# A change to a kernel

A Trainium2 kernel in raw Bass. Each change is traced through the code before it is run; then its result is given, and at the end why.

## The inputs

From the reference program:

~~~python
kernel_name = 'mk_metaformer_d4_conv_nchw128_r2_08458f'
~~~

The reference program's inputs, by name, type and shape:

~~~text
x: float32 [4, 64, 128, 128]
L0_conv_qkv_w: float32 [192, 64]
L0_conv_proj_w: float32 [64, 64]
L0_conv_proj_b: float32 [64]
L0_conv_bias_table: float32 [225, 4]
L0_ffn_gate_w: float32 [32, 64]
L0_ffn_gate_b: float32 [32]
L0_ffn_weight1: float32 [32, 65, 256]
L0_ffn_weight2: float32 [32, 257, 64]
L1_conv_gamma: float32 [64]
L1_conv_beta: float32 [64]
L1_conv_w_lbp: float32 [64, 64, 3, 3]
L1_conv_w_1x1: float32 [64, 64, 1, 1]
L1_conv_b_1x1: float32 [64]
L1_ffn_router_w: float32 [64, 8]
L1_ffn_router_b: float32 [8]
L1_ffn_expert_w: float32 [8, 64, 64]
L1_ffn_expert_b: float32 [8, 64]
L2_conv_kernel_td: float32 [64, 1, 9, 64]
L2_conv_kernel_dt: float32 [64, 1, 9, 64]
L2_conv_kernel_lr: float32 [64, 1, 9, 64]
L2_conv_kernel_rl: float32 [64, 1, 9, 64]
L2_ffn_gate_w: float32 [32, 64]
L2_ffn_gate_b: float32 [32]
L2_ffn_weight1: float32 [32, 65, 256]
L2_ffn_weight2: float32 [32, 257, 64]
L3_conv_w_d: float32 [4, 64, 1, 1, 1]
L3_conv_w_u: float32 [4, 64, 1, 3, 3]
L3_conv_w_r: float32 [4, 64, 1, 3, 3]
L3_conv_w_l: float32 [4, 64, 1, 3, 3]
L3_conv_bn_d: float32 [4, 4, 64]
L3_conv_bn_u: float32 [4, 4, 64]
L3_conv_bn_r: float32 [4, 4, 64]
L3_conv_bn_l: float32 [4, 4, 64]
L3_ffn_router_w: float32 [64, 8]
L3_ffn_router_b: float32 [8]
L3_ffn_expert_w: float32 [8, 64, 64]
L3_ffn_expert_b: float32 [8, 64]
~~~

## The kernel

This version passes the check below. Parts that the changes do not touch are left out, as marked.

~~~python
import numpy as np
import concourse.bass as bass
from concourse import mybir
from contextlib import ExitStack
FP32 = mybir.dt.float32
ALU = mybir.AluOpType
ACT = mybir.ActivationFunctionType
AX = mybir.AxisListType
B, C, H, W = 4, 64, 128, 128
S = H * W
class Link:
    def __init__(self, eng, sem):
        self.eng, self.sem, self.base, self.n = eng, sem, 0, 0
# ... lines 14 to 29 left out
class Arena:
# ... lines 31 to 36 left out
    def sb(self, name, shape, dt=FP32):
        return self.ctx.enter_context(self.nc.sbuf_tensor(f"{self.stage}_{name}", shape, dt))
    def ps(self, name, shape, dt=FP32):
        return self.ctx.enter_context(self.nc.psum_tensor(f"{self.stage}_{name}", shape, dt))
    def sem(self, name):
        self.sems.append(self.nc.alloc_semaphore(name=f"{self.stage}_{name}"))
        return self.sems[-1]
def eye(pool, link, m):
    link(pool.memset(m, 0.0))
    link(pool.affine_select(out=m, in_=m, compare_op=ALU.not_equal, fill=1.0, base=0,
                            pattern=[[-1, 128]], channel_multiplier=1))
# ... lines 48 to 69 left out
def stage_window_attention(nc, x, qkv_w, proj_w, proj_b, bias_table, tok):
    WS, NH, SHIFT = 8, 4, 4
    STEP = 4
    NSTEP = W // WS // STEP
    T = STEP * WS * WS
    STRIPS = H // WS
    NX = 4
    SCALE = float(C // NH) ** -0.5
    EPS = 1e-6
    with ExitStack() as ctx:
# ... lines 80 to 96 left out
        bias = a.sb("bias", [128, 2, 2, NH, 64])
        cut = a.sb("cut", [128, 3, 64])
        xs = a.sb("xs", [128, NX, 8, 128])
# ... lines 100 to 102 left out
        qs = a.sb("qs", [128, STEP, 2, 64])
        ks = a.sb("ks", [128, NH, T])
        vs = a.sb("vs", [128, NSTEP, STEP, 128])
# ... lines 106 to 126 left out
        x_in = [a.sem(f"x_in{i}") for i in range(NX)]
# ... lines 128 to 185 left out
        def _(sp):
# ... lines 187 to 200 left out
            def load(bp, i, n, k):
                sp.wait_ge(x1_ready, n + 1)
                for half, r in enumerate(halves(i)):
                    src = x[bass.ds(2 * bp, 2), :, bass.ds(r, 4), :].rearrange("g c h w -> (g c) h w")
# ... lines 205 to 362 left out
        def _(act):
            act.wait_ge(w_turned, 1)
            act.activation(w_cols[:, :, :].rearrange("p m c -> p (m c)"), pL[:, :], ACT.Copy).then_inc(w_ready, 1)
            def save_qk(s, j):
                act.wait_ge(qkv_ready, s + 2)
                act.wait_ge(scores_ready, s + 1)
                for g in range(2):
                    act.activation(qs[:, :, g, :], pQK[:, 0, :].rearrange("p (w q) -> p w q", q=64), ACT.Copy,
                                   scale=gmask[:, g:g + 1])
# ... lines 372 to 386 left out
            def save_proj(u, j, n, par):
# ... lines 388 to 390 left out
                cols = yr[:, par, :, 4 * 8 * j:4 * 8 * j + 32].rearrange("p r (w c) -> p w r c", c=WS)
                act.activation(cols, pO[:, 1, :].rearrange("p (w r c) -> p w r c", w=STEP, r=WS), ACT.Identity,
                               bias=pb[:, 0:1]).then_inc(yr_ready, 1)
# ... lines 394 to 397 left out
            def log(m, half):
                rows = slice(4 * half, 4 * half + 4)
                act.wait_ge(var_ready, 2 * m + half + 1)
                act.activation(sq[:, rows, :].rearrange("p r c -> p (r c)"), pL[:, :], ACT.Ln,
                               bias=eps[:, 0:1]).then_inc(log_ready, 1)
# ... lines 403 to 564 left out
def stage_choice_ffn(nc, stage, tok, gate_w, gate_b, weight1, weight2):
    E, K, HID = 32, 8, 256
    TS = 8
    TILE = 128 * TS
# ... lines 569 to 571 left out
    with ExitStack() as ctx:
# ... lines 573 to 585 left out
        xs = a.sb("xs", [128, B, TS, C])
# ... lines 587 to 592 left out
        at = a.sb("at", [128, K], U32)
# ... lines 594 to 600 left out
        rows = a.sb("rows", [128, K, C])
# ... lines 602 to 620 left out
        pC = a.ps("pC", [128, 512])
# ... lines 622 to 631 left out
        x_in = [a.sem(f"x_in{i}") for i in range(B)]
# ... lines 633 to 648 left out
        rows_in = a.sem("rows_in")
# ... lines 650 to 723 left out
        def _(dve):
# ... lines 725 to 740 left out
            def scale(t, b, n):
# ... lines 742 to 794 left out
        def _(act):
# ... lines 796 to 809 left out
            def save_logits(t, b, n):
# ... lines 811 to 814 left out
                for m in range(2):
                    act.activation(out[:, m, :, :], pG[m][:, :].rearrange("q (j p) -> q j p", p=128), ACT.Identity,
                                   bias=gb[:, 0:1]).then_inc(logits_saved, 1)
# ... lines 818 to 836 left out
        def _(pe):
# ... lines 838 to 846 left out
            def turn(t, b, n):
# ... lines 848 to 887 left out
            for j in range(K):
# ... lines 889 to 892 left out
                for k in range(j, K):
                    m = same_before[:, j % 2, :] if k == j else same[:, j % 2, k, :]
                    ins = pe.matmul(pB[:, k:k + 1], m, ones[:, 0:1], start=(j == 0 and k == 0), stop=(k == j),
                                    skip_group_check=True)
                ins.then_inc(summed, 1)
def stage_conv_bn(nc, tok, gamma, beta, w_lbp, w_1x1, b_1x1):
    TS = 8
    TILE = 128 * TS
    R, P2 = TILE // W, W // 2
# ... lines 902 to 904 left out
    with ExitStack() as ctx:
        a = Arena(nc, ctx, "cb")
        ident = a.sb("ident", [128, 128])
        halves = a.sb("halves", [128, 128])
        ones = a.sb("ones", [1, 128])
        brow = a.sb("brow", [1, 2, C])
        bias = a.sb("bias", [128, 1, 2, C])
# ... lines 912 to 920 left out
        xs = a.sb("xs", [128, B, TS, C])
# ... lines 922 to 931 left out
        pC = [a.ps(f"pC{i}", [128, 512]) for i in range(2)]
# ... lines 933 to 941 left out
        x_in = [a.sem(f"x_in{i}") for i in range(B)]
# ... lines 943 to 960 left out
        conv_ready = a.sem("conv_ready")
# ... lines 962 to 968 left out
        def over_strips(eng, body, link=None, per=0):
# ... lines 970 to 986 left out
        def _(sp):
# ... lines 988 to 990 left out
            for p in range(2):
                part = slice(64 * p, 64 * p + 64)
# ... lines 993 to 1062 left out
        def _(dve):
# ... lines 1064 to 1075 left out
            for m, pi, po, tap in parity_blocks(3, 1):
                rows, cols = slice(64 * pi, 64 * pi + 64), slice(64 * po, 64 * po + 64)
# ... lines 1078 to 1088 left out
            def scale(t, b, n):
# ... lines 1090 to 1114 left out
            def add_relu(b, i, n, par):
                dve.wait_ge(conv_ready, n + 3)
                dve.wait_ge(mixed, n + 1)
                dve.scalar_tensor_tensor(y[:, par, :, :].rearrange("p r w -> p (r w)"), pC[par][:, :], 0.0,
                                         u_flat(b, i), ALU.max, ALU.add).then_inc(y_ready, 1)
            def u_flat(b, i):
                return u[:, :, :, :].rearrange("p b r w -> p (b r w)")[:, bass.ds((b * H + i * R) * P2, R * P2)]
            def add_rest(n, par):
# ... lines 1123 to 1125 left out
                dve.tensor_tensor(h[:, par, :, :].rearrange("p t c -> p (t c)"),
                                  xs[:, par, :, :].rearrange("p t c -> p (t c)"), pY[par][:, :], ALU.add).then_inc(sum_ready, 1)
# ... lines 1128 to 1132 left out
        def _(act):
# ... lines 1134 to 1138 left out
            def root(t, b, n):
                s = st[:, b, 1, :]
                act.wait_ge(var_ready, n + 3)
                act.activation(s, s, ACT.Sqrt, bias=eps[:, 0:1], scale=1.0 / C).then_inc(std_ready, 1)
            def save(t, b, n):
                act.wait_ge(h_turned, n + 5)
                dst = u[:, b, bass.ds(t * R, R), :].rearrange("q r (a j) -> q j r a", j=TS // 2)
# ... lines 1146 to 1149 left out
            act.activation(mv[:, 4:5], pC[1][:, 0:1], ACT.Sqrt, bias=eps[:, 1:2]).then_inc(bn_std, 1)
            act.wait_ge(bn_ready, 1)
            def normalise(b, i, n, par, top, bottom):
                act.wait_ge(conv_ready, n + 1)
# ... lines 1154 to 1159 left out
                src = u[:, b, bass.ds(i * R + r0 - 1, r1 - r0), :]
# ... lines 1161 to 1170 left out
        def _(pe):
# ... lines 1172 to 1177 left out
            pe.transpose(pC[0][:, 0:128], w1_rows[:, :], ident[:, :]).then_inc(w_turned, 1)
# ... lines 1179 to 1183 left out
            pe.sem_inc(conv_ready, 1)
            def turn(t, b, n):
# ... lines 1186 to 1192 left out
            for k in range(2):
                pe.wait_ge(mean_in, k + 1)
                pe.matmul(pC[k][:, 0:1], halves[:, :], mv[:, k:k + 1], start=True, stop=True).then_inc(mean_out, 1)
            def convolve(n, par):
# ... lines 1197 to 1202 left out
                ins.then_inc(conv_ready, 1)
# ... lines 1204 to 1229 left out
def stage_top2_ffn(nc, stage, tok, router_w, router_b, expert_w, expert_b, gate_rows, rows=None, image=None):
    E = 8
    TS = 8
    J = 2 * TS
    TILE = 128 * TS
# ... lines 1235 to 1237 left out
    XR = 6
    HR = 3
    with ExitStack() as ctx:
# ... lines 1241 to 1247 left out
        xs = a.sb("xs", [128, XR, 2, TS, C] if rows is None else [128, TS, C])
# ... lines 1249 to 1278 left out
        x_in = [a.sem(f"x_in{i}") for i in range(XR if rows is None else 1)]
# ... lines 1280 to 1305 left out
        def over_beats(eng, body, link=None, per=0):
# ... lines 1307 to 1318 left out
        def tokens(m):
            return tok[m * 2 * TILE:(m + 1) * 2 * TILE, :].rearrange("(a p j) c -> p a (j c)", a=2, j=TS)
# ... lines 1321 to 1332 left out
        def _(sp):
# ... lines 1334 to 1342 left out
            def load(m):
                since(sp, out_ready, 2 * (m - XR) + 2)
                sp.dma_start(xs[:, m % XR, :, :, :].rearrange("p a j c -> p a (j c)"),
                             tokens(m)).then_inc(x_in[m % XR], 16)
            def load_columns(t):
                since(sp, joined, t)
                sp.dma_start(xs[:, :, :].rearrange("p t c -> p (t c)"), tokens_of_columns(t)).then_inc(x_in[0], 16)
# ... lines 1350 to 1353 left out
            def spread_gates(m, i):
                sp.wait_ge(g_out[m % 2], 16 * (m // 2 + 1))
                for q in range(4):
                    since(sp, mixed, 8 * (m - 1) + 4 * i + q + 1)
                    src = gate_rows[m, 2 * q:2 * q + 2, 1024 * i:1024 * i + 1024]
                    sp.dma_start(z[:, i, q, :], src.partition_broadcast(C)).then_inc(g_in[i][q], 16)
            def store(m):
                if rows is None:
                    sp.wait_ge(y_ready, 2 * m + 2)
                    sp.dma_start(tokens(m), y[:, m % 2, :, :, :].rearrange("p a j c -> p a (j c)")).then_inc(stored[m % 2], 16)
                elif (m + 1) * J % W == 0:
                    b = m * J // W
                    sp.wait_ge(y_ready, 2 * m + 2)
                    for cs in (slice(16 * i, 16 * i + 16) for i in range(4)):
                        dst = image[b:b + 1, cs, :, :].rearrange("a c (r s) w -> s r (a c) w", s=2)
                        for s in range(2):
                            src = rows[H // 2 * s:H // 2 * (s + 1), cs, b:b + 1, :].rearrange("p c a w -> p c (a w)")
                            sp.dma_start(dst[s], src).then_inc(stored[0], 16)
# ... lines 1372 to 1404 left out
        def _(pool):
# ... lines 1406 to 1411 left out
            if rows is not None:
                def join(m):
                    for i in range(2):
                        pool.wait_ge(x_in[0], 32 * m.n + 16 * i + 16)
                        pool.tensor_tensor(x_of(m, i), x_of(m, i), xs[:, :, :], ALU.add).then_inc(joined, 1)
                over_beats(pool, join)
        @block.vector
        def _(dve):
# ... lines 1420 to 1427 left out
            def stats(m):
                if rows is None:
                    dve.wait_ge(x_in[m.k], m.q * 16 + 16)
# ... lines 1431 to 1441 left out
                dve.tensor_tensor(var, var, rest, ALU.add).then_inc(var_ready, 1)
# ... lines 1443 to 1501 left out
        def _(act):
            act.wait_ge(const_ready, 1)
            def root(m):
                act.wait_ge(var_ready, m.n + 1)
                act.activation(mom[:, 2, :], mom[:, 2, :], ACT.Sqrt, bias=eps[:, 0:1], scale=1.0 / C).then_inc(std_ready, 1)
            def normalise(m, i):
# ... lines 1508 to 1510 left out
                for j in range(TS):
                    at = slice(TS * i + j, TS * i + j + 1)
                    ins = act.activation(h[:, i, j, 0:C - 1, :], bcast(x[:, j, 0:C - 1], C - 1, 2), ACT.Identity,
                                         bias=nm[:, m.k % 2, at], scale=sd[:, m.k % 2, at])
# ... lines 1515 to 1582 left out
        def _(pe):
            pe.wait_ge(const_ready, 1)
            pe.wait_ge(b_in, 16 * 2)
            def turn(m, i):
# ... lines 1587 to 1658 left out
def stage_sweeps(nc, tok, kernels):
    TS = 8
    TILE = 128 * TS
    R, P2 = TILE // W, W // 2
# ... lines 1663 to 1670 left out
    with ExitStack() as ctx:
# ... lines 1672 to 1678 left out
        xs = a.sb("xs", [128, B, TS, C])
# ... lines 1680 to 1688 left out
        pC = [a.ps(f"pC{i}", [128, 512]) for i in range(2)]
# ... lines 1690 to 1697 left out
        x_in = [a.sem(f"x_in{i}") for i in range(B)]
# ... lines 1699 to 1709 left out
        conv_ready = [a.sem(f"conv_ready{c}") for c in range(2)]
# ... lines 1711 to 1713 left out
        put_back = a.sem("put_back")
# ... lines 1715 to 1728 left out
        def over_steps(eng, sweep, body):
            g0 = sweep * STEPS
            par0 = FIRST[sweep]
            def at(t, k):
# ... lines 1733 to 1735 left out
            with eng.Fori(0, (STEPS - 1) // 2) as t:
                for k in (1, 2):
                    body(at(t, k), g0 + 2 * t + k, (par0 + k) % 2)
            body(at(STEPS // 2, 1), g0 + STEPS, (par0 + STEPS) % 2)
        FIRST = [0, 1, 0, 1]
        def block_rows(c, w0):
            v = tok[2 * c * S:(2 * c + 2) * S, :].rearrange("(q m w) c -> q m w c", m=2, w=W)
            return v[:, :, bass.ds(w0, BL), :]
        def exchange(n, half, odd):
            b, q = n // (CHUNKS // B), n % (CHUNKS // B)
            v = y[64 * half:64 * half + 64, bass.ds(b, 1), bass.ds(16 * q, 16), :]
            return v.rearrange("p a (r m) w -> p m (a r) w", m=2)[:, odd, :, :]
        def over_chunks(eng, body):
            with eng.Fori(0, CHUNKS // 2) as t:
                for k in range(2):
                    body(2 * t + k, k)
        def over_blocks(eng, body):
            body(0, 0, True)
            with eng.Fori(0, NB // 2 - 1) as t:
# ... lines 1755 to 1758 left out
        def _(sp):
# ... lines 1760 to 1764 left out
            with sp.Fori(0, NT) as t:
                for b in range(B):
                    sp.wait_ge(centered, B * t + b + 1)
                    sp.dma_start(xs[:, b, :, :], tok[bass.ds(b * S + t * TILE, TILE), :].rearrange(
                        "(p j) c -> p j c", j=TS)).then_inc(x_in[b], 16)
# ... lines 1770 to 1780 left out
            with sp.Fori(0, NB // 2 - 1) as t:
# ... lines 1782 to 1792 left out
        def _(pool):
            link = Link(pool, pool_done)
            for s in (var_ready, put_back, u_saved):
# ... lines 1796 to 1810 left out
            def center(t, b, n):
                pool.wait_ge(mean_ready, n + 1)
                pool.wait_ge(h_turned, n + 1)
                pool.tensor_tensor(h[:, b, :, :], xs[:, b, :, :], bcast(st[:, b, 0, :], TS), ALU.subtract).then_inc(centered, 1)
# ... lines 1815 to 1821 left out
        def _(dve):
            link = Link(dve, dve_done)
            dve.wait_ge(const_ready, 1)
            for s in range(4):
# ... lines 1826 to 1833 left out
                for m, pi, po, tap in parity_blocks(KW, KW // 2):
                    rows, cols = slice(64 * pi, 64 * pi + 64), slice(64 * po, 64 * po + 64)
                    ins = dve.tensor_copy(wc[rows, s, m + 2, cols], k_tap[rows, tap, :])
                ins.then_inc(k_ready, 1)
                dve.wait_ge(k_ready, s + 1)
            def total(t, b, n):
                dve.wait_ge(x_in[b], 16 * (t + 1))
                dve.tensor_reduce(st[:, b, 0, :], xs[:, b, :, :], AX.X, ALU.add).then_inc(total_ready, 1)
# ... lines 1842 to 1844 left out
            def variance(t, b, n):
                dve.wait_ge(squared, n + 1)
                dve.tensor_reduce(st[:, b, 1, :], sq[:, b % 2, :, :], AX.X, ALU.add).then_inc(var_ready, 1)
            def scale(t, b, n):
# ... lines 1849 to 1854 left out
            pipelined(dve, NT, [(total, 3), (variance, 1), (mean, 3), (scale, 0)])
            def make(sweep, c, i, g, par, r=None):
                dve.wait_ge(conv_ready[c], g)
# ... lines 1858 to 1861 left out
                dve.scalar_tensor_tensor(row[par][c][:, :, PAD:PAD + P2],
                                         pC[c][:, 0:2 * P2].rearrange("p (b w) -> p b w", b=2), 0.0,
                                         line(sweep, c, i), ALU.max, ALU.add).then_inc(row_ready[c], 1)
            dve.wait_ge(u_saved, B * NT + 2)
            for sweep in range(3):
                if sweep != 1:
                    for c in range(2):
                        if sweep == 2:
                            dve.wait_ge(put_back, CHUNKS + 1)
# ... lines 1871 to 1873 left out
                if sweep == 1:
                    for c in range(2):
                        dve.wait_ge(saved[c], 2 * STEPS + 2)
                    def move(n, k):
                        dve.wait_ge(taken, n + 1)
                        lo = exchange(n, 0, 1)
                        dve.tensor_copy(exchange(n, 1, 0), lo).then_inc(moved, 1)
# ... lines 1881 to 1883 left out
            def add(c, r, s, buf):
                dve.wait_ge(turned[c], r + 1)
                dve.tensor_tensor(xw[:, buf, c, :, BL - 1 - s, :], xw[:, buf, c, :, BL - 1 - s, :],
                                  pT[c][:, 0:128].rearrange("q (m c) -> q m c", m=2), ALU.add).then_inc(added[c], 1)
            def last(i, buf, first):
                pair0 = i * (-BL // 2) + (NB - 1) * (BL // 2)
                dve.wait_ge(w_loaded[buf], 64 * ((i - buf) // 2 + 1))
                for s in range(BL + 1):
# ... lines 1892 to 1894 left out
                    if s > 0:
                        for c in range(2):
                            add(c, BL * i + s - 1, s - 1, buf)
            over_blocks(dve, last)
        @block.scalar
        def _(act):
# ... lines 1901 to 1905 left out
            def root(t, b, n):
                s = st[:, b, 1, :]
                act.wait_ge(var_ready, n + 3)
                act.activation(s, s, ACT.Sqrt, bias=eps[:, 0:1], scale=1.0 / C).then_inc(std_ready, 1)
            def save(t, b, n):
                act.wait_ge(h_turned, n + 5)
                dst = y[:, b, bass.ds(t * R, R), :].rearrange("q r (a j) -> q j r a", j=TS // 2)
                act.activation(dst, pH[b % 2][:, :].rearrange("q (j r a) -> q j r a", j=TS // 2, r=R),
# ... lines 1914 to 1918 left out
            for sweep in range(3):
                firsts = 2 if sweep == 2 else 1
                over_steps(act, sweep, lambda i, g, par: [save_row(sweep, c, i, g, par, firsts) for c in range(2)])
                if sweep == 1:
                    for c in range(2):
                        act.wait_ge(saved[c], 2 * STEPS + 2)
                    def take(n, k):
                        act.wait_ge(put_back, n)
                        act.activation(swap[:, k, :, :], exchange(n, 1, 0), ACT.Copy).then_inc(taken, 1)
                    def put(n, k):
                        act.wait_ge(moved, n + 1)
                        act.activation(exchange(n, 0, 1), swap[:, k, :, :], ACT.Copy).then_inc(put_back, 1)
                    act.activation(swap[:, 0, :, :], exchange(0, 1, 0), ACT.Copy).then_inc(taken, 1)
                    with act.Fori(0, CHUNKS // 2 - 1) as t:
# ... lines 1933 to 1949 left out
        def _(pe):
# ... lines 1951 to 1964 left out
            def turn(t, b, n):
# ... lines 1966 to 1971 left out
            pipelined(pe, NT, [(turn, 0)])
            def conv(sweep, c, g, par, firsts):
                pe.wait_ge(row_ready[c], g - 1 + firsts)
                for m in range(5):
                    ins = pe.matmul(pC[c][:, 0:2 * P2], wc[:, sweep, m, :], row[1 - par][c][:, :, m:m + P2],
                                    start=(m == 0), stop=(m == 4))
                ins.then_inc(conv_ready[c], 1)
# ... lines 1979 to 1986 left out
            def last(i, buf, first):
# ... lines 1988 to 1991 left out
                    if s > 0:
                        for c in range(2):
                            turn_out(c, BL * i + s - 1, (FIRST[3] + s - 1) % 2)
# ... lines 1995 to 2005 stand in the diff
    SC, BI, NP = 0, 4 * IT, 8 * IT
    ITS = 4 * IT
    GROUPS = C // NC
    with ExitStack() as ctx:
        a = Arena(nc, ctx, "sp")
# ... lines 2011 to 2030 stand in the diff
        pC = [a.ps(f"pC{i}", [128, 512]) for i in range(NC)]
        pool_done = a.sem("pool_done")
        dve_done = a.sem("dve_done")
# ... lines 2034 to 2042 left out
        x_in = [a.sem(f"x_in{i}") for i in range(B)]
        total_ready = a.sem("total_ready")
        mean_ready = a.sem("mean_ready")
        inverted = a.sem("inverted")
        centered = a.sem("centered")
        squared = a.sem("squared")
# ... lines 2049 to 2084 stand in the diff
                sp.dma_start(taps[:, d, :, :], w_dirs[d].rearrange("i c a k m -> c i (a k m)")).then_inc(taps_in, 16)
            for d in range(4):
                sp.dma_start(raw_bn[:, d, :, :, :].rearrange("p i k c -> p (i k c)"),
                             bns[d].rearrange("i k c -> (i k c)").partition_broadcast(128)).then_inc(p_in, 16)
            sp.dma_start(raw_d[:, :, :].rearrange("p i c -> p (i c)"),
                         w_d.rearrange("i c a k m -> (i c a k m)").partition_broadcast(128)).then_inc(p_in, 16)
            sp.wait_ge(vs_ready, 1)
            sp.dma_start(windows.rearrange("v c k m -> c v (k m)"),
                         vs[:, :, :, :, :].rearrange("c d i k m -> c (d i) (k m)")).then_inc(v_out, 16)
# ... lines 2094 to 2102 stand in the diff
                        at = ((j * (C + 1) + NC * g) * 4 + q) * 2 * R + row
                        src = bass.AP(windows.tensor, at, [[1, hi - lo], [2 * R, 4 * NC], [1, R]])
                        sp.dma_start(hankel[R * q + lo:R * q + hi, slot, :].rearrange("p (k m) -> p k m", m=R),
                                     src).then_inc(band_in[slot], 16)
# ... lines 2107 to 2130 stand in the diff
                                        base=-c0 - k, pattern=[[-1, c1 - c0]], channel_multiplier=1))
            for i, s in enumerate(SHIFTS):
                for c0 in (0, R):
                    set_diagonal(roll[:, i, :], c0, c0 + R - s // 2, s // 2)
                    set_diagonal(roll[:, i, :], c0 + R - s // 2, c0 + R, s // 2 - R)
# ... lines 2136 to 2139 left out
            def center(t, b, n):
                pool.wait_ge(mean_ready, n + 1)
                pool.wait_ge(y_ready, n + 1)
                pool.tensor_tensor(h[:, b, :, :], xs[:, b, :, :], bcast(st[:, b, 0, :], TS),
# ... lines 2144 to 2162 stand in the diff
            dve.wait_ge(vs_clear, 1)
# ... lines 2164 to 2177 stand in the diff
            bias_v = par[:, :, BI:NP].rearrange("p c (d i) -> p d i c", d=4)
            gam, bet, mean, var = (raw_bn[:, :, :, k, :] for k in range(4))
            dve.wait_ge(bn_std, 1)
            link(dve.reciprocal(var, var))
            link(dve.tensor_tensor(gam, gam, var, ALU.mult))
            link(dve.tensor_tensor(mean, mean, gam, ALU.mult))
            link(dve.tensor_tensor(bet, bet, mean, ALU.subtract))
            link(dve.tensor_scalar(bias_v, bet, 2.0, None, ALU.mult))
# ... lines 2186 to 2192 stand in the diff
                dve.tensor_scalar(st[:, b, 0, :], st[:, b, 0, :], 1.0 / C, None, ALU.mult).then_inc(mean_ready, 1)
            def variance(t, b, n):
                dve.wait_ge(squared, n + 1)
                dve.tensor_reduce(st[:, b, 1, :], sq[:, b % 2, :, :], AX.X, ALU.add).then_inc(var_ready, 1)
            def scale(t, b, n):
                s = st[:, b, 1, :]
                dve.wait_ge(std_ready, n + 1)
                dve.reciprocal(s, s).then_inc(inverted, 1)
                dve.wait_ge(inverted, n + 1)
                dve.tensor_tensor(columns(n, b, t), h[:, b, :, :], bcast(s, TS), ALU.mult).then_inc(y_ready, 1)
# ... lines 2203 to 2227 stand in the diff
            act.wait_ge(const_ready, 1)
            act.wait_ge(p_in, 16 * 5)
            var = raw_bn[:, :, :, 3, :]
            act.activation(var, var, ACT.Sqrt, bias=eps[:, 1:2]).then_inc(bn_std, 1)
# ... lines 2232 to 2235 left out
            def root(t, b, n):
                s = st[:, b, 1, :]
                act.wait_ge(var_ready, n + 3)
                act.activation(s, s, ACT.Sqrt, bias=eps[:, 0:1], scale=1.0 / C).then_inc(std_ready, 1)
# ... lines 2240 to 2323 stand in the diff
    gate_rows = nc.dram_tensor("gate_rows", (32, 8, 2048), FP32, kind="Internal").ap()
    stage_window_attention(nc, p["x"], p["L0_conv_qkv_w"], p["L0_conv_proj_w"], p["L0_conv_proj_b"],
                           p["L0_conv_bias_table"], tok)
    stage_choice_ffn(nc, "c0", tok, *(p["L0_ffn_" + n] for n in ("gate_w", "gate_b", "weight1", "weight2")))
    stage_conv_bn(nc, tok, *(p["L1_conv_" + n] for n in ("gamma", "beta", "w_lbp", "w_1x1", "b_1x1")))
    stage_top2_ffn(nc, "t1", tok, *(p["L1_ffn_" + n] for n in ("router_w", "router_b", "expert_w", "expert_b")), gate_rows)
    stage_sweeps(nc, tok, [p["L2_conv_kernel_" + n] for n in ("td", "dt", "lr", "rl")])
    stage_choice_ffn(nc, "c2", tok, *(p["L2_ffn_" + n] for n in ("gate_w", "gate_b", "weight1", "weight2")))
    windows = nc.dram_tensor("windows", (12, C + 1, 4, H), FP32, kind="Internal").ap()
    with nc.sbuf_tensor("passes", [128, C, B, W], FP32) as passes:
        stage_spread(nc, tok, p["L3_conv_w_d"], [p["L3_conv_w_" + n] for n in "url"],
                     [p["L3_conv_bn_" + n] for n in "durl"], passes, windows)
        stage_top2_ffn(nc, "t3", tok, *(p["L3_ffn_" + n] for n in ("router_w", "router_b", "expert_w", "expert_b")), gate_rows,
# ... lines 2337 to 2352 left out
~~~

## The check

Each version is built for the chip and then run in the instruction-level simulator with its race detector on. The run must end, and the outputs must be finite and agree with the reference within bounds. A version can fail by a data race, a semaphore race, a deadlock, NaN or inf, wrong values, a read of memory that it has not written, or a refusal by the build. The simulator fills memory that was never written with NaN and refuses most reads of bytes that still belong to an earlier tile.

## Change 1, to the kernel above

~~~diff
--- before.py
+++ after.py
@@ -1995,11 +1995,11 @@
             over_blocks(pe, last)
 def stage_spread(nc, tok, w_d, w_dirs, bns, y, windows):
     IT = 4
-    NC = 4
+    NC = 8
     TS = 8
     NT = W // TS
     NV = 3 * IT
-    SLOTS = 3
+    LOADS, BANDS = 2, 3
     R = H // 2
     EPS_LN, EPS_BN = 1e-6, 1e-3
     SHIFTS = [H // 2 ** (IT - i) for i in range(IT)]
@@ -2011,20 +2011,18 @@
         eps = a.sb("eps", [128, 2])
         par = a.sb("par", [128, C, NP])
         roll = a.sb("roll", [128, IT, 128])
-        work = a.sb("work", [128, 6144])
-        bands = a.sb("bands", [128, 2 * SLOTS * NC * 4 * R])
-        wrap = a.sb("wrap", [128, NC, 2, 128])
-        half = a.sb("half", [128, 2])
+        work = a.sb("work", [128, 12 * 512])
+        bands = a.sb("bands", [128, LOADS * NC * 4 * R + BANDS * NC * 3 * R])
+        side = a.sb("side", [128, 2, 512])
         taps = a.sb("taps", [C, 3, IT, 9])
         st = a.sb("st", [128, B, 2, TS])
         xs = work[:, 0:2048].rearrange("p (n t c) -> p n t c", n=B, t=TS)
         h = work[:, 2048:4096].rearrange("p (n t c) -> p n t c", n=B, t=TS)
         sq = work[:, 4096:5120].rearrange("p (n t c) -> p n t c", n=2, t=TS)
-        x = [work[:, 2048 * k:2048 * k + 2048].rearrange("p (q n) -> p q n", q=NC) for k in range(2)]
-        rel = work[:, 4096:6144].rearrange("p (q n) -> p q n", q=NC)
-        hankel, band = (bands[:, SLOTS * NC * 4 * R * k:SLOTS * NC * 4 * R * (k + 1)].rearrange(
-            "p (s n) -> p s n", s=SLOTS) for k in range(2))
-        vs = bands[0:C + 1, :].rearrange("c (d i k m) -> c d i k m", d=3, i=IT, k=4)
+        x = work[:, :].rearrange("p (k n) -> p k n", k=12)
+        hankel = bands[:, 0:LOADS * NC * 4 * R].rearrange("p (s n) -> p s n", s=LOADS)
+        band = bands[:, LOADS * NC * 4 * R:].rearrange("p (s q k m) -> p s q k m", s=BANDS, q=NC, k=3)
+        vs = bands[0:C + 1, 0:3 * IT * 4 * 2 * R].rearrange("c (d i k m) -> c d i k m", d=3, i=IT, k=4)
         raw = y[:, :, :, :].rearrange("p c b w -> p (c b w)")
         raw_bn = raw[:, 0:16 * IT * C].rearrange("p (d i k c) -> p d i k c", d=4, i=IT, k=4)
         raw_d = raw[:, 16 * IT * C:17 * IT * C].rearrange("p (i c) -> p i c", i=IT)
@@ -2049,36 +2047,43 @@
         var_ready = a.sem("var_ready")
         std_ready = a.sem("std_ready")
         y_ready = a.sem("y_ready")
-        band_in = [a.sem(f"band_in{i}") for i in range(SLOTS)]
-        turn_due = a.sem("turn_due")
-        band_ready = [a.sem(f"band_ready{i}") for i in range(SLOTS)]
+        band_in = [a.sem(f"band_in{i}") for i in range(LOADS)]
+        band_ready = a.sem("band_ready")
+        y_done = a.sem("y_done")
         x_ready = [a.sem(f"x_ready{i}") for i in range(NC)]
         conv_ready = [a.sem(f"conv_ready{i}") for i in range(NC)]
         relu_ready = [a.sem(f"relu_ready{i}") for i in range(NC)]
+        round_done = [a.sem(f"round_done{i}") for i in range(NC // 2)]
         block = ctx.enter_context(nc.Block())
-        def tokens(b, t):
-            v = tok[b * S:b * S + S, :].rearrange("(r s w) c -> s r w c", r=R, s=2)
-            return v[:, :, bass.ds(t * TS, TS), :].rearrange("s r t c -> s r (t c)")
+        def tokens(b, t, q):
+            v = tok[b * S:b * S + S, :].rearrange("(r x) c -> r x c", r=R)
+            return v[:, bass.ds(16 * t, 16), :].rearrange("r (i q w) c -> q r i (w c)", q=2, w=2)[q]
         def columns(n, b, t):
             v = y[:, :, bass.ds(b, 1), bass.ds(TS * t, TS)]
             return v.rearrange("p c a w -> p (a w) c")
         def channel(g, q):
-            return y[:, bass.ds(NC * g + q, 1), :, :].rearrange("p a b w -> p (a b w)")
+            return y[:, NC * g + q, :, :].rearrange("p b w -> p (b w)")
+        def place(i, q):
+            return x[:, (q, q, 8 + q if q < 4 else q - 4, 4 + q)[i // IT], :]
         def x_before(g, i, q):
-            return channel(g, q) if i == 0 else x[(i // IT) % 2][:, q, :]
+            return channel(g, q) if i == 0 else place(i, q)
+        def swapped(i, q):
+            return i >= IT and q % 2 == 1
+        def aside(i, q):
+            return swapped(i, q) and q % 4 == 1
         def row_parts(j):
             return [(0, R)] if j >= IT else [(0, R - SHIFTS[j] // 2), (R - SHIFTS[j] // 2, R)]
-        def bands_before(slot, j):
-            return 16 * sum(2 * len(row_parts(k)) for k in range(j) if k % SLOTS == slot)
-        def spans(j, step):
+        def loads_before(slot, j):
+            return 16 * sum(2 * len(row_parts(k)) for k in range(j) if k % LOADS == slot)
+        def spans(j, step, around=False):
             n = (32, 16, 8)[j // IT]
             s = (0, SHIFTS[j % IT] // 8, -(SHIFTS[j % IT] // 16))[j // IT]
-            lo, hi = max(0, -step), min(n, n - step)
-            cut = n - (step + s) % n if (step + s) % n else n
-            if (step + s) < 0 and -(step + s) < n:
-                cut = -(step + s)
+            lo, hi = (0, n) if around else (max(0, -step), min(n, n - step))
+            turn = (step + s) % n
+            cut = n - turn if turn else n
             parts = [(p, e) for p, e in ((lo, min(hi, cut)), (max(lo, cut), hi)) if p < e]
-            return n, [(p, e, (p + step + s) % n) for p, e in parts]
+            return [(p, e, (p + turn) % n) for p, e in parts]
+        halves = (slice(0, R), slice(R, 128))
         @block.sync
         def _(sp):
             for d in range(3):
@@ -2094,9 +2099,11 @@
             with sp.Fori(0, NT) as t:
                 for b in range(B):
                     sp.wait_ge(centered, B * t + b + 1)
-                    sp.dma_start(xs[:, b, :, :].rearrange("p t c -> p (t c)"), tokens(b, t)).then_inc(x_in[b], 16)
+                    for q in range(2):
+                        sp.dma_start(xs[halves[q], b, :, :].rearrange("p (i w) c -> p i (w c)", w=2),
+                                     tokens(b, t, q)).then_inc(x_in[b], 16)
             def load_band(g, j):
-                slot = j % SLOTS
+                slot = j % LOADS
                 for q in range(2):
                     for lo, hi in row_parts(j):
                         row = (lo + (SHIFTS[j] // 2 if j < IT else 0)) % R
@@ -2107,24 +2114,15 @@
             sp.wait_ge(v_out, 16)
             for g in range(GROUPS):
                 for j in range(NV):
-                    if NV * g + j >= SLOTS:
-                        sp.wait_ge(band_ready[j % SLOTS], (NV * g + j) // SLOTS)
+                    if NV * g + j >= LOADS:
+                        sp.wait_ge(band_ready, NV * g + j - LOADS + 1)
                     load_band(g, j)
         @block.gpsimd
         def _(pool):
             link = Link(pool, pool_done)
-            for s in relu_ready:
-                pool.sem_inc(s, 1)
-            for s in x_ready:
-                pool.sem_inc(s, 1)
-            for s in conv_ready:
-                pool.sem_inc(s, SLOTS)
             pool.memset(eps[:, 0:1], EPS_LN)
             pool.memset(eps[:, 1:2], EPS_BN)
             pool.memset(bands[0:C + 1, :], 0.0).then_inc(vs_clear, 1)
-            link(pool.memset(half[:, :], 0.0))
-            for k in range(2):
-                link(pool.memset(half[R * k:R * k + R, k:k + 1], 1.0))
             link(pool.memset(roll[:, :, :], 0.0))
             def set_diagonal(m, c0, c1, k):
                 link(pool.affine_select(out=m[:, c0:c1], in_=m[:, c0:c1], compare_op=ALU.not_equal, fill=1.0,
@@ -2144,19 +2142,34 @@
                                    ALU.subtract).then_inc(centered, 1)
             pipelined(pool, NT, [(center, 3)])
             def turn_over(g, j):
-                slot, n = j % SLOTS, 4 * R if j == 2 * IT else 3 * R
-                pool.wait_ge(band_in[slot], g * bands_before(slot, NV) + bands_before(slot, j + 1))
+                pool.wait_ge(band_in[j % LOADS], g * loads_before(j % LOADS, NV) + loads_before(j % LOADS, j + 1))
+                last = NV * g + j - BANDS
+                if last >= 0:
+                    for q in range(NC - 4, NC):
+                        pool.wait_ge(conv_ready[q], 2 * (ITS * (last // NV) + IT + last % NV + 1))
+                src = hankel[:, j % LOADS, :].rearrange("p (q n) -> p q n", q=NC)[:, :, 0:3 * R]
+                dst = band[:, (NV * g + j) % BANDS, :, :, :].rearrange("p q k m -> p q (k m)")
+                pool.tensor_copy(dst, src[:, :, ::-1]).then_inc(band_ready, 1)
+            def put_back(g, q):
+                pool.wait_ge(x_ready[q], ITS * (g + 1))
+                src = place(ITS - 1, q).rearrange("p (b s m k) -> p s b m k", b=B, s=2, m=8)
+                dst = channel(g, q).rearrange("p (b m s k) -> p s b m k", b=B, s=2, m=8)
+                for here in range(2):
+                    for there in range(2):
+                        ins = pool.tensor_copy(dst[halves[there], here], src[halves[here], there])
+                        if here == 0 or there == 0:
+                            link(ins)
+                ins.then_inc(y_done, 1)
+                pool.wait_ge(y_done, NC * g + q + 1)
+            for j in range(BANDS):
+                turn_over(0, j)
+            for g in range(GROUPS):
+                for j in range(BANDS, NV):
+                    turn_over(g, j)
                 for q in range(NC):
-                    pool.wait_ge(conv_ready[q], ITS * g + j + 1 + (IT if j >= SLOTS else 0))
-                pool.sem_inc(turn_due, 1)
-                src, dst = (v[:, slot, :].rearrange("p (q n) -> p q n", q=NC) for v in (hankel, band))
-                if j == 2 * IT:
-                    for k, m in enumerate((slice(128, 256), slice(0, 128))):
-                        pool.tensor_scalar(wrap[:, :, k, :], src[:, :, m][:, :, ::-1], half[:, k:k + 1], None, ALU.mult)
-                pool.tensor_copy(dst[:, :, 0:n], src[:, :, 0:n][:, :, ::-1]).then_inc(band_ready[slot], 1)
-            with pool.Fori(0, GROUPS) as g:
-                for j in range(NV):
-                    turn_over(g, j)
+                    put_back(g, q)
+                    if g < GROUPS - 1 and q in (3, 5, 7):
+                        turn_over(g + 1, (q - 3) // 2)
         @block.vector
         def _(dve):
             link = Link(dve, dve_done)
@@ -2164,14 +2177,11 @@
             dve.wait_ge(taps_in, 16 * 3)
             for d in range(3):
                 dil = (1, 2, 4)[d]
-                i0 = 1 if d == 2 else 0
                 for kh in range(3):
                     at = R - 1 + dil * (kh - 1)
                     w = taps[:, d, :, 3 * kh:3 * kh + 3]
-                    dve.tensor_copy(vs[0:C, d, i0:IT, 0:3, at], w[:, i0:IT, :])
-                    ins = dve.tensor_copy(vs[0:C, d, i0:IT, 3, at], w[:, i0:IT, 0])
-                    if d == 2:
-                        ins = dve.tensor_copy(vs[0:C, d, 0, 1:4, at], w[:, 0, :])
+                    dve.tensor_copy(vs[0:C, d, 0:IT, 0:3, at], w[:, 0:IT, :])
+                    ins = dve.tensor_copy(vs[0:C, d, 0:IT, 3, at], w[:, 0:IT, 0])
             ins.then_inc(vs_ready, 1)
             dve.wait_ge(p_in, 16 * 5)
             scale_v = par[:, :, SC:BI].rearrange("p c (d i) -> p d i c", d=4)
@@ -2186,7 +2196,7 @@
             link(dve.tensor_scalar(scale_v, gam, 2.0, None, ALU.mult))
             dve.tensor_tensor(scale_v[:, 0, :, :], scale_v[:, 0, :, :], raw_d, ALU.mult).then_inc(par_ready, 1)
             def total(t, b, n):
-                dve.wait_ge(x_in[b], 16 * (t + 1))
+                dve.wait_ge(x_in[b], 32 * (t + 1))
                 dve.tensor_reduce(st[:, b, 0, :], xs[:, b, :, :], AX.X, ALU.add).then_inc(total_ready, 1)
             def mean(t, b, n):
                 dve.wait_ge(total_ready, n + 1)
@@ -2203,25 +2213,33 @@
             pipelined(dve, NT, [(total, 3), (variance, 1), (mean, 3), (scale, 0)])
             dve.wait_ge(y_ready, B * NT + 4)
             def add(g, i, q):
-                old, new = x_before(g, i, q), x[((i + 1) // IT) % 2][:, q, :] if i < ITS - 1 else channel(g, q)
-                if i % IT < IT - 1:
-                    return dve.tensor_tensor(new, old, rel[:, q, :], ALU.add)
-                was = {IT - 1: "p (b m s k) -> p s b k m", 2 * IT - 1: "p (b k m s) -> p s b k m",
-                       3 * IT - 1: "p (b k m s) -> p s b k m", 4 * IT - 1: "p (b s k m) -> p s b k m"}[i]
-                now = {IT - 1: "p (b s k m) -> p s b k m", 2 * IT - 1: "p (b s k m) -> p s b k m",
-                       3 * IT - 1: "p (b s k m) -> p s b k m", 4 * IT - 1: "p (b m s k) -> p s b k m"}[i]
-                groups, low = {IT - 1: (B, 2), 2 * IT - 1: (2 * B, 2), 3 * IT - 1: (2 * B, 4), 4 * IT - 1: (B, 8)}[i]
-                src, inc = (v.rearrange(was, b=groups, s=2, k=low) for v in (old, rel[:, q, :]))
-                dst = new.rearrange(now, b=groups, s=2, k=low)
-                for here in range(2):
-                    for there in range(2):
-                        p, o = slice(R * here, R * here + R), slice(R * there, R * there + R)
-                        ins = dve.tensor_tensor(dst[o, here], src[p, there], inc[p, there], ALU.add)
-                return ins
-            with dve.Fori(0, GROUPS) as g:
+                old, new = x_before(g, i, q), place(min(i + 1, ITS - 1), q)
+                rel = side[:, q // 4, :] if aside(i, q) else pC[q][:, :]
+                crossed = swapped(i, q) and not aside(i, q)
+                if i in (2 * IT - 1, 3 * IT - 1):
+                    lanes, low = ((16, 2), (8, 4))[i // IT - 1]
+                    src, inc = (v.rearrange("p (b m s k) -> p s b m k", b=2 * B, s=2, m=lanes) for v in (old, rel))
+                    dst = new.rearrange("p (b m s k) -> p s b m k", b=2 * B, s=2, m=lanes)
+                    for here in range(2):
+                        beside = halves[1 - here] if crossed else halves[here]
+                        for there in range(2):
+                            ins = dve.tensor_tensor(dst[halves[there], here], src[halves[here], there], inc[beside, there], ALU.add)
+                    return ins
+                if crossed:
+                    for here in range(2):
+                        ins = dve.tensor_tensor(new[halves[here], :], old[halves[here], :], rel[halves[1 - here], :], ALU.add)
+                    return ins
+                return dve.tensor_tensor(new, old, rel, ALU.add)
+            for g in range(GROUPS):
                 for i in range(ITS):
                     for q in range(NC):
-                        dve.wait_ge(relu_ready[q], ITS * g + i + 2)
+                        dve.wait_ge(relu_ready[q], ITS * g + i + 1)
+                        if g > 0 and i == 0 and q >= 4:
+                            dve.wait_ge(y_done, NC * (g - 1) + q - 4 + 1)
+                        if g > 0 and i == 2 * IT - 1 and q < 4:
+                            dve.wait_ge(y_done, NC * (g - 1) + q + 4 + 1)
+                        if i in (2 * IT - 1, 3 * IT - 1) and q >= 4:
+                            dve.wait_ge(x_ready[q - 4], ITS * g + i + 1)
                         add(g, i, q).then_inc(x_ready[q], 1)
         @block.scalar
         def _(act):
@@ -2240,84 +2258,77 @@
             pipelined(act, NT, [(root, 1), (square, 2)])
             act.wait_ge(y_ready, B * NT + 4)
             act.wait_ge(par_ready, 1)
+            def relu(g, i, q, out, rows_out, rows_in):
+                c = NC * g + q
+                return act.activation(out[rows_out, :], pC[q][rows_in, :], ACT.Relu, bias=par[rows_in, c, BI + i:BI + i + 1],
+                                      scale=par[rows_in, c, SC + i:SC + i + 1])
             for g in range(GROUPS):
                 for i in range(ITS):
                     for q in range(NC):
-                        act.wait_ge(conv_ready[q], ITS * g + i + 1 + SLOTS)
-                        if i == 0:
-                            act.wait_ge(x_ready[q], ITS * g + 1)
-                        c = NC * g + q
-                        act.activation(rel[:, q, :], pC[q][:, :], ACT.Relu, bias=par[:, c, BI + i:BI + i + 1],
-                                       scale=par[:, c, SC + i:SC + i + 1]).then_inc(relu_ready[q], 1)
+                        act.wait_ge(conv_ready[q], 2 * (ITS * g + i + 1))
+                        if aside(i, q):
+                            relu(g, i, q, side[:, q // 4, :], halves[0], halves[1])
+                            ins = relu(g, i, q, side[:, q // 4, :], halves[1], halves[0])
+                        else:
+                            ins = relu(g, i, q, pC[q], slice(0, 128), slice(0, 128))
+                        ins.then_inc(relu_ready[q], 1)
         @block.tensor
         def _(pe):
             pe.wait_ge(const_ready, 1)
             pe.wait_ge(y_ready, B * NT + 4)
-            def band_of(q, j):
-                return band[:, j % SLOTS, 4 * R * q:4 * R * (q + 1)]
-            def product(q, j, v, rows, to, weights, part, **flags):
-                n, (lo, hi, at) = part
-                out = pC[q][to, :].rearrange("p (a n) -> p a n", n=n)
-                cols = v[rows, :].rearrange("p (a n) -> p a n", n=n)
-                return pe.matmul(out[:, :, lo:hi], band_of(q, j)[rows, weights], cols[:, :, at:at + hi - lo],
-                                 skip_group_check=True, **flags)
-            whole, low, high = slice(0, 128), slice(0, R), slice(R, 128)
-            def ready(g, i, q):
+            MINUS, MIDDLE, PLUS = range(3)
+            AT = ((2, 1, 0), (0, 2, 1))
+            def rounds(i):
+                if i == 3 * IT:
+                    back = spans(i - IT, -1, True)
+                    here = [(0, 8, 0)]
+                    return [[(0, 1, MIDDLE, here), (1, 0, MIDDLE, back)],
+                            [(0, 0, PLUS, here), (1, 1, PLUS, [(0, 7, 0)])],
+                            [(0, 0, MINUS, [(1, 8, 0)]), (1, 1, MINUS, back)]]
                 j = i - IT
-                pe.wait_ge(x_ready[q], ITS * g + i + 1)
-                pe.wait_ge(band_ready[j % SLOTS], NV // SLOTS * g + j // SLOTS + 1)
-            def centre(g, i, q):
+                return [[(0, 0, MIDDLE, spans(j, 0)), (1, 1, MIDDLE, spans(j, 0))],
+                        [(0, 1, MINUS, spans(j, 0)), (1, 0, PLUS, spans(j, 0))],
+                        [(0, 1, PLUS, spans(j, 1)), (1, 0, MINUS, spans(j, -1))]]
+            def one_round(g, i, pair, r):
                 j = i - IT
-                n, parts = spans(j, 0)
-                for k, part in enumerate(parts):
-                    product(q, j, x[(i // IT) % 2][:, q, :], whole, whole, slice(R, 3 * R), (n, part), start=(k == 0), stop=False)
-            def edge(i, q, step):
-                j = i - IT
-                rows, to = (high, low) if step < 0 else (low, high)
-                n, parts = spans(j, step)
-                last = []
-                for k, part in enumerate(parts):
-                    last.append((j, x[(i // IT) % 2][:, q, :], rows, to, slice(0, R), (n, part)))
-                return last
-            def conv_pair(g, i, qs):
-                for q in qs:
-                    ready(g, i, q)
-                    centre(g, i, q)
-                for steps in ((-1, 1), (1, -1)):
-                    lists = [edge(i, q, d) for q, d in zip(qs, steps)]
-                    most = max(len(v) for v in lists)
-                    for k in range(most):
-                        for q, d, v in zip(qs, steps, lists):
-                            if k < len(v):
-                                final = steps == (1, -1) and k == len(v) - 1
-                                ins = product(q, *v[k], start=False, stop=final)
-                                if final:
-                                    ins.then_inc(conv_ready[q], 1)
-            def conv_across(g, i, q):
-                j, v = i - IT, x[(i // IT) % 2][:, q, :].rearrange("p (a n) -> p a n", n=8)
-                out, m = pC[q][:, :].rearrange("p (a n) -> p a n", n=8), band_of(q, j)
-                ready(g, i, q)
-                pe.matmul(out[:, :, 0:7], m[:, 0:128], v[:, :, 0:7], start=True, stop=False, skip_group_check=True)
-                pe.matmul(out[:, :, 1:8], m[:, 128:256], v[:, :, 0:7], start=False, stop=False, skip_group_check=True)
-                pe.matmul(out[:, :, 7:8], wrap[:, q, 0, :], v[:, :, 7:8], start=False, stop=False, skip_group_check=True)
-                pe.matmul(out[:, :, 0:1], wrap[:, q, 1, :], v[:, :, 7:8], start=False, stop=True,
-                          skip_group_check=True).then_inc(conv_ready[q], 1)
-            with pe.Fori(0, GROUPS) as g:
+                low = (2, 4, 8)[j // IT]
+                for q in (2 * pair, 2 * pair + 1):
+                    if r == 0:
+                        pe.wait_ge(x_ready[q], ITS * g + i)
+                if r == 0:
+                    pe.wait_ge(band_ready, NV * g + j + 1)
+                else:
+                    pe.wait_ge(round_done[pair], 8 * (NV * g + j) + 4 * r)
+                turns = []
+                for q in (2 * pair, 2 * pair + 1):
+                    v = place(i, q).rearrange("p (a m) -> p a m", m=R)
+                    out = pC[q][:, :].rearrange("p (a m) -> p a m", m=R)
+                    for k, to, tap, parts in rounds(i)[r]:
+                        to = 1 - to if swapped(i, q) else to
+                        turns.append((q, k, to, tap, parts, v, out))
+                for n in range(2):
+                    for q, k, to, tap, parts, v, out in turns:
+                        if n < len(parts):
+                            lo, hi, at = parts[n]
+                            ins = pe.matmul(out[halves[to], :, low * lo:low * hi],
+                                            band[halves[k], (NV * g + j) % BANDS, q, AT[k][tap], :],
+                                            v[halves[k], :, low * at:low * (at + hi - lo)],
+                                            start=(r == 0 and n == 0), stop=(r == 2 and n == len(parts) - 1),
+                                            skip_group_check=True)
+                            if n == len(parts) - 1:
+                                ins.then_inc(conv_ready[q] if r == 2 else round_done[pair], 1)
+            for g in range(GROUPS):
                 for i in range(IT):
                     for q in range(NC):
-                        if i == 0:
-                            pe.wait_ge(relu_ready[q], ITS * g + 1)
-                        else:
-                            pe.wait_ge(x_ready[q], ITS * g + i + 1)
+                        if ITS * g + i > 0:
+                            pe.wait_ge(x_ready[q], ITS * g + i)
                         pe.matmul(pC[q][:, :], roll[:, i, :], x_before(g, i, q), start=True,
-                                  stop=True).then_inc(conv_ready[q], 1)
+                                  stop=True).then_inc(conv_ready[q], 2)
                 for i in range(IT, ITS):
-                    if i == 3 * IT:
-                        for q in range(NC):
-                            conv_across(g, i, q)
-                    else:
-                        for k in range(0, NC, 2):
-                            conv_pair(g, i, (k, k + 1))
+                    for pair in (0, 2):
+                        for r in range(3):
+                            for p in (pair, pair + 1):
+                                one_round(g, i, p, r)
 def build_program(nc, p, out):
     PICKS = 4 * 32 * 8
     tok = nc.dram_tensor("tokens", (B * S + PICKS, C), FP32, kind="Internal").ap()
~~~

### Trace

1. Hunks in order.
- Constants: `NC` 4 to 8, `SLOTS` becomes `LOADS, BANDS = 2, 3`.
- Buffers: `work` is 12 slots of 512; `bands` is resized; `side` replaces `wrap` and `half`; new views `x`, `hankel`, `band`, `vs`.
- Semaphores and helpers: `band_ready` single, `y_done`, `round_done`; new `tokens`, `place`, `swapped`, `aside`, `spans`.
- SP: two token loads per tile; band loads wait on `band_ready`.
- Pool: seed increments gone, `turn_over` rewritten, `put_back` new.
- DVE: tap copies lose the special case; `total` waits 32; `add` rewritten.
- ACT: ReLU in place in PSUM, or into `side`.
- PE: convolution in three rounds of 64x64 tiles.

2. Space. `IT=4`, so `NP=32`. Bytes per partition: `passes` 131072, `par` 8192, `roll` 2048, `work` 24576, `bands` 4*(4096+4608)=34816, `side` 4096, `taps` 432, `st` 256, `eps` 8. The sum is 205496, against about 208 KiB = 212992. It fits. Eight `pC` tiles of 2 KiB fill exactly eight banks, and `pC` is the only PSUM tile printed for this stage. `vs` needs 6144 of 8704 columns.

3. Token layout. `"r (i q w) c -> q r i (w c)"` over 16 positions gives x = 16t+4i+2q+w. So the partition half is w1, and a column is (b, h0, w6..w2, w0). The old pass-0 exit put half = w1 and columns (h0, w0, w6..w2), so the split now comes from the load. `roll` acts on r in both halves and does not care about columns. Both loads add 16 to `x_in[b]`, and `total` waits `32 * (t + 1)`, the full count; the next pair is held by `centered`.

4. Layout through the passes.
- i=7 (lanes 16, low 2): half w1 trades with w2, columns (b,h0)(w6..w3)(w1,w0), `low`=4, n=16.
- i=11: half becomes w3, `low`=8, n=8.
- `put_back` reads (b s m k) with s=h0 and m=w6..w4, and writes `dst[halves[there], here]`: half h0, column (m, w3, k). That is plain w, which is what the next stage's `rows[H // 2 * s...]` expects.

5. Taps. `turn_over` reverses 192 entries, so block = 2 - raw. Half 0 has raw taps 0,1,2, hence `AT[0]=(2,1,0)`. Half 1 is loaded one k later, raw taps 1,2,0, so MINUS is block 0, MIDDLE 2, PLUS 1: `(0, 2, 1)`. Both match. The deleted copies served the old across layout only; k=3 still holds tap 0.

6. Is the table in `rounds` right? With u=2n+half, MINUS into half 1 comes from half 0 at the same n, and into half 0 from half 1 at n-1 (`spans(j, -1)`). PLUS mirrors it. For i=12 the roll is one u: MIDDLE is x[u-1] with wrap, PLUS x[u] for u<=14 (`(0, 7, 0)`), MINUS x[u-2] for u>=1 (`(1, 8, 0)` for half 0, wrapped for half 1). `back` gives (0,1,7),(1,8,0). All agree.

7. PSUM bits. Round 0 writes each output half from one k, `start` only on part 0. That clears only the two quadrants of that half; part 1 finds clear bits and overwrites. Round 0 covers all columns, i=12 included. Rounds 1 and 2 then accumulate. Do different row tiles meet in one bank quadrant? In a round, even q uses (0,0),(1,1) or the crossed pair, in separate quadrants; odd q flips `to` and has its own bank. The next round waits `8*(NV*g+j)+4*r`; four increments come per round in r=0,1, so 4, 8, then 12, 16. Collision between rounds is closed by that wait.

8. Counts. Pass 0 adds 2 to `conv_ready[q]`; round 2 adds 1 for each of two turns. ACT waits `2*(ITS*g+i+1)`: 2 first, 256 last. The seeds are gone and the waits drop accordingly: `relu_ready` i+1, `x_ready` `ITS*g+i`. An increment of 2 on a matmul is unusual, though `then_inc` already takes other amounts for DMA.

9. Reuse of `pC` and `side`. PE at i waits `x_ready[q]` = `ITS*g+i`, so add i-1 has read the bank. `side` is rewritten only after that conv. ReLU in place is 4-byte, legal for ACT. `add` takes one PSUM and one SBUF input; crossed halves (q=3,7) differ between PSUM and SBUF, while the Trainium skill's VectorE page restricts two SBUF inputs. With `side`, both SBUF inputs start at `halves[here]`.

10. Slots in `x`.
- i=7, q=4 writes slot 0 after `x_ready[0]` reaches 8.
- i=11, q=0 writes slot 4, last read at i=7 by q=4; DVE has passed q=4's i=8 chain.
- i=11, q=4 writes slot 8, guarded by `x_ready[0]`.
- g=1, i=0, q=4 writes slot 4, still holding channel 0's result: waits `y_done` 1.
- g=1, i=7, q=0 writes slot 8: waits `y_done` 5.
Each is closed.

11. Bands. Load n waits `band_ready` n-1, so turn n-2 is done. `turn_over` n waits for conv n-3 on q=4..7; PE issues q=0..3 earlier and the TensorE page states matmuls complete in program order. `band` overlaps `vs`, but its first write follows `band_in`, which follows `v_out`.

12. Deadlock? Pool runs turns 3..11, `put_back` 0..3, turn (g+1,0), 4,5, turn 1, 6,7, turn 2. Turn (g+1,2) needs only conv 11 of g. Group g's bands are all made before its first `put_back`. DVE's `y_done` waits ask only for group g-1. At g=7 the extra turns are skipped. No cycle appears.

13. `put_back` uses Pool copies from partitions 0-63 to 64-127 and back. The Trainium skill speaks of a core's own 16 partitions and does not say whether a Pool copy may change start partition; DVE and ACT move halves here. Operands are SBUF only, with three free dims. The first three copies are linked, and the last is covered by the wait on `y_done`. The channel's readers at i=0 finished long before `x_ready` 16(g+1).

14. Weighing. No fault found. The riskiest accesses are the Pool copies across halves, then the slot reuse, which `dve.wait_ge(y_done, NC * (g - 1) + q - 4 + 1)` closes, and the tile rounds closed by `round_done`. The forecast is a pass, with the remainder on a build refusal or a PSUM conflict.

Verdict before the run: it passes the check (chance of passing: 75 in 100).

### Result

The version passed the check. It also gave the right result on a Trainium2 chip.

## Why change 1 passed

A near version failed with a data race:

~~~text
RaceCondition: Single-core race (core 0)
WRITE(sp_work) without proper synchronization with prior op READ(sp_work) which is DVE instruction #5863, but this WRITE is only synchronized with DVE instructions through #5862.
Prior Instruction I-18036 : DVE TensorTensor wait:S[sp_relu_ready0]>=8 out=[dt.float32@sp_work_set+4096:[[6144, 64], [4, 128], [1, 2]]] in=[dt.float32@sp_work_set:[[6144, 64], [4, 128], [1, 2]], dt.float32@sp_pC0_set:[[512, 64], [4, 128], [1, 2]]] op=AluOpType.add 
[cut]
~~~

From that version to this one:

~~~diff
--- before.py
+++ after.py
@@ -2239,4 +2239,6 @@
                         if g > 0 and i == 2 * IT - 1 and q < 4:
                             dve.wait_ge(y_done, NC * (g - 1) + q + 4 + 1)
+                        if i in (2 * IT - 1, 3 * IT - 1) and q >= 4:
+                            dve.wait_ge(x_ready[q - 4], ITS * g + i + 1)
                         add(g, i, q).then_inc(x_ready[q], 1)
         @block.scalar
~~~

The place most likely to break is slot reuse at a layout change. `place` sends channel q below 4 to slot 8+q and channel q of 4 or more to slot q-4 for i=8..11. At i=7 `add(g, 7, 0)` therefore reads slot 0, and `add(g, 7, 4)` writes slot 0 a few DVE instructions later. At i=11 the same happens with slot 8.

The line that holds this is `dve.wait_ge(x_ready[q - 4], ITS * g + i + 1)`. In group 0 at i=7 it waits for 8, which only the last of the four instructions of `add(0, 7, 0)` brings.

The near version lacks this wait. Its message names the reader: wait `S[sp_relu_ready0]>=8` means g=0, i=7, q=0. It reads `sp_work_set` at offset 0 (slot 0) and writes offset 4096 (slot 8). The writer is not printed; likely it is in `add(0, 7, 4)`. Its own wait on `relu_ready[4]` reaches back only to i=6 adds, which fits "only synchronized with DVE instructions through #5862".

The deciding rule follows from the message together with the code, in which only DVE writes `x` during the passes: DVE queue order does not order a write after an earlier DVE read. The VectorE page says DRAIN does not make a same-engine read-after-write safe; it does not state this write-after-read case. The near version on a chip: not run.

The trace in hindsight. The forecast was right. Step 10 decided it: it placed channel 4's write in slot 0 at i=7 behind `x_ready[0]` at 8, and its write of slot 8 at i=11 behind the same semaphore. Recounting gives 205496 bytes, waits of 2 to 256 on `conv_ready`, `y_done` values 1 and 5, and the `round_done` values.

Step 14 singled out the `y_done` wait; the near run shows that the `x_ready[q - 4]` wait, named in step 10, was the closer danger.

The right result on a chip settles two open doubts for this kernel: the increment of 2 on a matmul (step 8) and the Pool copies across halves (step 13).

To carry over. When channels trade buffer slots within one pass of a loop, find for each write the last read of that slot, even on the same DVE queue, and require a wait that covers it or an explicit drain.
